# A change to a kernel

A Trainium2 kernel in Tile for eight cores. Each change is traced through the code before it is run; then its result is given, and at the end why.

## The inputs

From the reference program:

~~~python
kernel_name = 'mk_xattn_ffn_d1_seqx_r4_cf60b7'
~~~

The reference program's inputs, by name, type and shape, before any split over the cores:

~~~text
x: bfloat16 [16, 112, 256]
ctx_1024: bfloat16 [16, 375, 256]
L0_xattn_Wq: bfloat16 [256, 256]
L0_xattn_bq: bfloat16 [256]
L0_xattn_Wk: bfloat16 [256, 256]
L0_xattn_bk: bfloat16 [256]
L0_xattn_Wv: bfloat16 [256, 256]
L0_xattn_bv: bfloat16 [256]
L0_ffn_weight: bfloat16 [256, 256]
L0_ffn_gamma: bfloat16 [256]
L0_ffn_beta: bfloat16 [256]
~~~

## The kernel

This version passes the check below.

~~~python
import concourse.bass as bass
import concourse.tile as tile
from concourse import mybir
from concourse.libnrt import (
    PhysicalAddress,
    get_dma_mask_from_physical,
    logical_to_physical_core_id,
)
from concourse.masks import make_identity
F32 = mybir.dt.float32
BF = mybir.dt.bfloat16
HF = mybir.dt.float16
ALU = mybir.AluOpType
ACTF = mybir.ActivationFunctionType
AX = mybir.AxisListType
NB, S, D, T = 2, 112, 256, 375
TP, TC = 125, 3
EPS = 1e-5
ROUND = 1536.0
CORES = ("core_a", "core_b", "hbm")
def input_shard_spec():
    return {
        "x": (CORES, None, None),
        "ctx_1024": (CORES, None, None),
    }
def kernel(tc, ins, outs):
    nc = tc.nc
    x, ctx = ins["x"], ins["ctx_1024"]
    out = outs[0]
    pid = nc.sync.partition_id()
    with (
        tc.tile_pool(name="sb", bufs=1) as sb,
        tc.tile_pool(name="ptp", bufs=2, space=bass.MemoryType.PSUM) as ptp,
        tc.tile_pool(name="pmm", bufs=4, space=bass.MemoryType.PSUM) as pmm,
        tc.tile_pool(name="psm", bufs=2, space=bass.MemoryType.PSUM) as psm,
    ):
        xs = sb.tile([S, NB, D], BF, name="xs")
        nc.sync.dma_start(out=xs[:], in_=x.rearrange("b s d -> s b d"))
        wq = sb.tile([128, 2, D], BF, name="wq")
        nc.scalar.dma_start(out=wq[:], in_=ins["L0_xattn_Wq"].rearrange("(p c) d -> p c d", c=2))
        wk = sb.tile([128, 2, D], BF, name="wk")
        nc.sync.dma_start(out=wk[:], in_=ins["L0_xattn_Wk"].rearrange("(p c) d -> p c d", c=2))
        cx = []
        for b in range(NB):
            c = sb.tile([TP, TC, D], BF, name=f"cx{b}")
            (nc.scalar if b else nc.sync).dma_start(out=c[:], in_=ctx[b].rearrange("(p c) d -> p c d", c=TC))
            cx.append(c)
        wv = sb.tile([128, 2, D], BF, name="wv")
        nc.scalar.dma_start(out=wv[:], in_=ins["L0_xattn_Wv"].rearrange("(c p) d -> p c d", c=2))
        wf = sb.tile([128, 2, D], BF, name="wf")
        nc.sync.dma_start(out=wf[:], in_=ins["L0_ffn_weight"].rearrange("(c p) d -> p c d", c=2))
        bq = sb.tile([128, 2], BF, name="bq")
        nc.scalar.dma_start(out=bq[:], in_=ins["L0_xattn_bq"].rearrange("(p c) -> p c", c=2))
        gam = sb.tile([128, 2], BF, name="gam")
        nc.scalar.dma_start(out=gam[:], in_=ins["L0_ffn_gamma"].rearrange("(c p) -> p c", c=2), allow_slow_non_contiguous=True)
        bet = sb.tile([128, 2], BF, name="bet")
        nc.scalar.dma_start(out=bet[:], in_=ins["L0_ffn_beta"].rearrange("(c p) -> p c", c=2), allow_slow_non_contiguous=True)
        bv = sb.tile([S, D], BF, name="bv")
        nc.sync.dma_start(out=bv[:], in_=ins["L0_xattn_bv"][:].unsqueeze(0).broadcast_to([S, D]))
        idf = sb.tile([128, 128], F32, name="idf")
        make_identity(nc, idf[:])
        idb = sb.tile([128, 128], BF, name="idb")
        nc.gpsimd.tensor_copy(out=idb[:], in_=idf[:])
        idh = sb.tile([128, 128], HF, name="idh")
        nc.gpsimd.tensor_copy(out=idh[:], in_=idf[:])
        ones = sb.tile([128, 128], F32, name="ones")
        nc.gpsimd.memset(ones[:], 1.0)
        negr = sb.tile([128, S], HF, name="negr")
        nc.gpsimd.memset(negr[:], -ROUND)
        gamf = sb.tile([128, 2], F32, name="gamf")
        nc.gpsimd.tensor_copy(out=gamf[:], in_=gam[:])
        betf = sb.tile([128, 2], F32, name="betf")
        nc.gpsimd.tensor_copy(out=betf[:], in_=bet[:])
        def rstd(name, var, scale, bias):
            t = sb.tile([S, 1], F32, name=name + "l")
            nc.scalar.activation(out=t[:], in_=var, func=ACTF.Ln, scale=scale, bias=bias)
            r = sb.tile([S, 1], F32, name=name + "r")
            nc.scalar.activation(out=r[:], in_=t[:], func=ACTF.Exp, scale=-0.5)
            return r
        def norm(name, src, scale, bias):
            st = sb.tile([S, 6], F32, name=name + "st")
            nc.vector.bn_stats(out=st[:], in_=src)
            mv = sb.tile([S, 2], F32, name=name + "mv")
            nc.vector.bn_aggr(out=mv[:], in_=st[:])
            r = rstd(name + "v", mv[:, 1:2], scale, bias)
            z = sb.tile([S, D], HF, name=name + "z")
            nc.vector.tensor_scalar(out=z[:], in0=src, scalar1=mv[:, 0:1], scalar2=r[:], op0=ALU.subtract, op1=ALU.mult)
            return z
        pxT = ptp.tile([128, 2, NB, S], HF, name="tp")
        for b in range(NB):
            z = norm(f"n1{b}", xs[:, b], 1.0, EPS)
            for c in range(2):
                nc.tensor.transpose(pxT[:, c, b], z[:, c * 128:(c + 1) * 128], idh[:S, :S])
        xT = sb.tile([128, 2, NB * S], HF, name="xT")
        nc.vector.tensor_copy(out=xT[:], in_=pxT[:].rearrange("p c b s -> p c (b s)"))
        pM = pmm.tile([128, 2, D], F32, name="mm")
        for c in range(2):
            for k in range(2):
                nc.tensor.matmul(pM[:, c], wq[:, k, c * 128:(c + 1) * 128], wk[:, k], start=(k == 0), stop=(k == 1))
        M = sb.tile([128, 2, D], HF, name="M")
        nc.scalar.copy(out=M[:], in_=pM[:])
        pcb = psm.tile([128, 2], F32, name="sm")
        for c in range(2):
            for k in range(2):
                nc.tensor.matmul(pcb[:, c:c + 1], wk[:, k, c * 128:(c + 1) * 128], bq[:, k:k + 1], start=(k == 0), stop=(k == 1))
        cb = sb.tile([128, 2], F32, name="cb")
        nc.vector.tensor_copy(out=cb[:], in_=pcb[:])
        cT = []
        for b in range(NB):
            p = ptp.tile([128, 2, TC, 128], BF, name="tp")
            for k in range(2):
                for c in range(TC):
                    nc.tensor.transpose(p[:, k, c, :TP], cx[b][:, c, k * 128:(k + 1) * 128], idb[:TP, :TP])
            t = sb.tile([128, 2, TC, TP], HF, name=f"cT{b}")
            if b:
                nc.vector.tensor_copy(out=t[:], in_=p[:, :, :, :TP])
            else:
                nc.scalar.copy(out=t[:], in_=p[:, :, :, :TP])
            cT.append(t)
        pw = ptp.tile([128, 2, D], BF, name="tp")
        for k in range(2):
            for c in range(2):
                nc.tensor.transpose(pw[:, k, c * 128:(c + 1) * 128], wv[:, c, k * 128:(k + 1) * 128], idb[:])
        wvT = sb.tile([128, 2, D], HF, name="wvT")
        nc.scalar.copy(out=wvT[:], in_=pw[:])
        pq = pmm.tile([128, 2, NB * S], F32, name="mm")
        for c in range(2):
            for k in range(2):
                nc.tensor.matmul(pq[:, c], M[:, k, c * 128:(c + 1) * 128], xT[:, k], start=(k == 0), stop=(k == 1))
        qT = sb.tile([128, 2, NB * S], HF, name="qT")
        for c in range(2):
            nc.vector.tensor_scalar(out=qT[:, c], in0=pq[:, c], scalar1=cb[:, c:c + 1], scalar2=None, op0=ALU.add)
        xb = sb.tile([S, NB, D], F32, name="xb")
        for b in range(NB):
            nc.gpsimd.tensor_tensor(out=xb[:, b], in0=xs[:, b], in1=bv[:], op=ALU.add)
        P, rs = [], []
        for b in range(NB):
            ps = pmm.tile([S, T], F32, name="mm")
            for k in range(2):
                nc.tensor.matmul(ps[:], qT[:, k, b * S:(b + 1) * S], cT[b][:, k].rearrange("p c t -> p (c t)"), start=(k == 0), stop=(k == 1))
            nm = sb.tile([S, 1], F32, name=f"nm{b}")
            nc.vector.tensor_reduce(out=nm[:], in_=ps[:], axis=AX.X, op=ALU.max, negate=True)
            p = sb.tile([S, T], HF, name=f"P{b}")
            sm = sb.tile([S, 1], F32, name=f"smx{b}")
            nc.scalar.activation(out=p[:], in_=ps[:], func=ACTF.Exp, bias=nm[:], scale=1.0, accum_out=sm[:])
            r = sb.tile([S, 1], F32, name=f"rs{b}")
            nc.vector.reciprocal(out=r[:], in_=sm[:])
            P.append(p)
            rs.append(r)
        V = sb.tile([TP, NB * TC, D], HF, name="V")
        for j in range(3):
            pv = pmm.tile([TP, 2, D], F32, name="mm")
            for i in range(2):
                b, c = divmod(2 * j + i, TC)
                for k in range(2):
                    nc.tensor.matmul(pv[:, i], cT[b][:, k, c], wvT[:, k], start=(k == 0), stop=(k == 1))
            nc.scalar.copy(out=V[:, 2 * j:2 * j + 2], in_=pv[:])
        aw = sb.tile([128, 2 * D], BF, name="aw")
        asum = sb.tile([128, 1], F32, name="asum")
        nc.scalar.activation(out=aw[:], in_=wf[:].rearrange("p c d -> p (c d)"), func=ACTF.Abs, accum_out=asum[:])
        pd = psm.tile([128, 1], F32, name="sm")
        nc.tensor.matmul(pd[:], ones[:], asum[:], start=True, stop=True)
        dl = sb.tile([128, 2], F32, name="dl")
        nc.vector.tensor_scalar(out=dl[:, 0:1], in0=pd[:], scalar1=1.0 / (D * D), scalar2=0.7, op0=ALU.mult, op1=ALU.mult)
        nc.vector.tensor_scalar(out=dl[:, 1:2], in0=dl[:, 0:1], scalar1=-1.0, scalar2=None, op0=ALU.mult)
        neg = sb.tile([128, 2, D], HF, name="neg")
        nc.gpsimd.tensor_scalar(out=neg[:], in0=wf[:], scalar1=dl[:, 1:2], scalar2=None, op0=ALU.is_lt)
        pos = sb.tile([128, 2, D], HF, name="pos")
        nc.gpsimd.tensor_scalar(out=pos[:], in0=wf[:], scalar1=dl[:, 0:1], scalar2=None, op0=ALU.is_gt)
        tw = sb.tile([128, 2, D], HF, name="tw")
        nc.gpsimd.tensor_tensor(out=tw[:], in0=pos[:], in1=neg[:], op=ALU.subtract)
        ptw = ptp.tile([128, 2, D], HF, name="tp")
        for k in range(2):
            for c in range(2):
                nc.tensor.transpose(ptw[:, k, c * 128:(c + 1) * 128], tw[:, c, k * 128:(k + 1) * 128], idh[:])
        twT = sb.tile([128, 2, D], HF, name="twT")
        nc.scalar.copy(out=twT[:], in_=ptw[:])
        sums = sb.tile([128, 2], F32, name="sums")
        junk = sb.tile([128, 2, D], F32, name="junk")
        nc.vector.scalar_tensor_tensor(out=junk[:].rearrange("p c d -> p (c d)"), in0=wf[:].rearrange("p c d -> p (c d)"), scalar=1.0, in1=tw[:].rearrange("p c d -> p (c d)"), op0=ALU.mult, op1=ALU.mult, accum_out=sums[:, 0:1])
        nc.vector.scalar_tensor_tensor(out=junk[:].rearrange("p c d -> p (c d)"), in0=tw[:].rearrange("p c d -> p (c d)"), scalar=1.0, in1=tw[:].rearrange("p c d -> p (c d)"), op0=ALU.mult, op1=ALU.mult, accum_out=sums[:, 1:2])
        pal = psm.tile([128, 2], F32, name="sm")
        nc.tensor.matmul(pal[:], ones[:], sums[:], start=True, stop=True)
        al = sb.tile([128, 3], F32, name="al")
        nc.vector.tensor_scalar(out=al[:, 0:1], in0=pal[:, 1:2], scalar1=1.0, scalar2=None, op0=ALU.max)
        nc.vector.reciprocal(out=al[:, 1:2], in_=al[:, 0:1])
        nc.vector.tensor_tensor(out=al[:, 2:3], in0=al[:, 1:2], in1=pal[:, 0:1], op=ALU.mult)
        x1 = sb.tile([S, NB, D], F32, name="x1")
        pzT = ptp.tile([128, 2, NB, S], HF, name="tp")
        for b in range(NB):
            pP = ptp.tile([TP, TC, S], HF, name="tp")
            for c in range(TC):
                nc.tensor.transpose(pP[:, c], P[b][:, c * TP:(c + 1) * TP], idh[:S, :S])
            PT = sb.tile([TP, TC, S], HF, name=f"PT{b}")
            nc.vector.tensor_copy(out=PT[:], in_=pP[:])
            pa = pmm.tile([S, D], F32, name="mm")
            for c in range(TC):
                nc.tensor.matmul(pa[:], PT[:, c], V[:, b * TC + c], start=(c == 0), stop=(c == TC - 1))
            nc.vector.scalar_tensor_tensor(out=x1[:, b], in0=pa[:], scalar=rs[b][:], in1=xb[:, b], op0=ALU.mult, op1=ALU.add)
            z = norm(f"n2{b}", x1[:, b], 1.0 + EPS, EPS * EPS)
            for c in range(2):
                nc.tensor.transpose(pzT[:, c, b], z[:, c * 128:(c + 1) * 128], idh[:S, :S])
        zT = sb.tile([128, 2, NB * S], F32, name="zT")
        for c in range(2):
            nc.scalar.activation(out=zT[:, c], in_=pzT[:, c].rearrange("p b s -> p (b s)"), func=ACTF.Identity, bias=betf[:, c:c + 1], scale=gamf[:, c:c + 1])
        am = sb.tile([128, 1], F32, name="am")
        nc.vector.tensor_reduce(out=am[:], in_=zT[:], axis=AX.XY, op=ALU.max, apply_absolute_value=True)
        pam = psm.tile([1, 128], F32, name="sm")
        nc.tensor.transpose(pam[:], am[:], idf[:])
        m1 = sb.tile([1, 1], F32, name="m1")
        nc.vector.tensor_reduce(out=m1[:], in_=pam[:], axis=AX.X, op=ALU.max)
        mall = sb.tile([1, 8], F32, name="mall")
        x2 = sb.tile([S, NB, D], BF, name="x2")
        every = sb.tile([S, 8, NB * D], BF, name="every")
        with tc.collective(replica_groups=[list(range(8))], shared_outs=[mall[:], every[:]], sems=2) as cc:
            inc = cc.remote_dma_broadcast_einops(mall[:], m1[:], remote_sem=cc.sems[0], repeat="R p f -> S p (R f)")
            cc.wait_inc(cc.sems[0], inc, acquire=[mall[:]])
            pg = psm.tile([128, 8], F32, name="sm")
            nc.tensor.matmul(pg[:], ones[0:1, :], mall[:], start=True, stop=True)
            g = sb.tile([128, 4], F32, name="g")
            nc.vector.tensor_reduce(out=g[:, 0:1], in_=pg[:], axis=AX.X, op=ALU.max)
            nc.vector.tensor_scalar(out=g[:, 1:2], in0=g[:, 0:1], scalar1=1e-8, scalar2=1.0 / 127.0, op0=ALU.max, op1=ALU.mult)
            nc.vector.reciprocal(out=g[:, 2:3], in_=g[:, 1:2])
            nc.vector.tensor_tensor(out=g[:, 3:4], in0=g[:, 1:2], in1=al[:, 2:3], op=ALU.mult)
            q0 = sb.tile([128, 2, NB * S], HF, name="q0")
            nc.vector.tensor_scalar(out=q0[:], in0=zT[:], scalar1=g[:, 2:3], scalar2=ROUND, op0=ALU.mult, op1=ALU.add)
            q = sb.tile([128, 2, NB * S], HF, name="q")
            nc.vector.tensor_scalar(out=q[:], in0=q0[:], scalar1=ROUND + 127.0, scalar2=ROUND - 127.0, op0=ALU.min, op1=ALU.max)
            for b in range(NB):
                po = pmm.tile([S, D], F32, name="mm")
                for k in range(2):
                    nc.tensor.matmul(po[:], negr[:], twT[:, k], start=(k == 0), stop=False)
                for k in range(2):
                    nc.tensor.matmul(po[:], q[:, k, b * S:(b + 1) * S], twT[:, k], start=False, stop=(k == 1))
                nc.vector.scalar_tensor_tensor(out=x2[:, b], in0=po[:], scalar=g[:S, 3:4], in1=x1[:, b], op0=ALU.mult, op1=ALU.add)
            for arm in tc.SwitchCoreId([mybir.EngineType.Pool]):
                rank = arm.logical % 8
                base = arm.logical - rank
                dst = logical_to_physical_core_id(base, arm.node_id_4)
                pa_ = PhysicalAddress.from_phys(dst, node_id=arm.node_id_4)
                if rank == 0:
                    total = 0
                    for r in range(1, 8):
                        src = logical_to_physical_core_id(base + r, arm.node_id_4)
                        total += get_dma_mask_from_physical(src, dst).bit_count()
                    cc.wait_inc(cc.sems[1], total, acquire=[every[:]])
                else:
                    cc.remote_dma(
                        every[:, rank], x2[:].rearrange("p b d -> p (b d)"), remote_sem=cc.sems[1],
                        pid=pa_.pnc, routing_id=pa_.rid,
                        dma_engine_mask=get_dma_mask_from_physical(arm.pa.phys, dst),
                    )
        ov = out.rearrange("(r b) s d -> s r b d", r=8)
        nc.sync.dma_start(out=ov[:, 0], in_=x2[:], cond=(pid == 0))
        nc.sync.dma_start(out=ov[:, 1:8], in_=every[:, 1:8].rearrange("p r (b d) -> p r b d", b=NB), cond=(pid == 0))
~~~

## The check

Each version is built for the chip and then run in the instruction-level simulator with its race detector on. The run must end, and the outputs must be finite and agree with the reference within bounds. A version can fail by a data race, a semaphore race, a deadlock, NaN or inf, wrong values, a read of memory that it has not written, or a refusal by the build. The simulator fills memory that was never written with NaN and refuses most reads of bytes that still belong to an earlier tile. Tile gives a tile its slot at its first write; tiles of one tag take their slots in the order in which the code first writes them, while other ready work may be reordered; a deadlock over slots is found when the kernel is built.

## Change 1, to the kernel above

~~~diff
--- before.py
+++ after.py
@@ -6,250 +6,329 @@
     get_dma_mask_from_physical,
     logical_to_physical_core_id,
 )
-from concourse.masks import make_identity
 F32 = mybir.dt.float32
 BF = mybir.dt.bfloat16
 HF = mybir.dt.float16
 ALU = mybir.AluOpType
 ACTF = mybir.ActivationFunctionType
 AX = mybir.AxisListType
+ET = mybir.EngineType
 NB, S, D, T = 2, 112, 256, 375
 TP, TC = 125, 3
 EPS = 1e-5
 ROUND = 1536.0
 CORES = ("core_a", "core_b", "hbm")
+HALF = ((0, 56), (56, 112))
 def input_shard_spec():
     return {
         "x": (CORES, None, None),
         "ctx_1024": (CORES, None, None),
     }
 def kernel(tc, ins, outs):
+    with (
+        tc.tile_pool(name="sb", bufs=1) as sb,
+        tc.tile_pool(name="ptp", bufs=3, space=bass.MemoryType.PSUM) as ptp,
+        tc.tile_pool(name="pmm", bufs=4, space=bass.MemoryType.PSUM) as pmm,
+        tc.tile_pool(name="psm", bufs=1, space=bass.MemoryType.PSUM) as psm,
+        tc.manual_schedule(engines={ET.PE, ET.Activation, ET.DVE, ET.Pool, ET.SP}),
+    ):
+        body(tc, ins, outs[0], sb, ptp, pmm, psm)
+def body(tc, ins, out, sb, ptp, pmm, psm):
     nc = tc.nc
     x, ctx = ins["x"], ins["ctx_1024"]
-    out = outs[0]
-    pid = nc.sync.partition_id()
-    with (
-        tc.tile_pool(name="sb", bufs=1) as sb,
-        tc.tile_pool(name="ptp", bufs=2, space=bass.MemoryType.PSUM) as ptp,
-        tc.tile_pool(name="pmm", bufs=4, space=bass.MemoryType.PSUM) as pmm,
-        tc.tile_pool(name="psm", bufs=2, space=bass.MemoryType.PSUM) as psm,
-    ):
-        xs = sb.tile([S, NB, D], BF, name="xs")
-        nc.sync.dma_start(out=xs[:], in_=x.rearrange("b s d -> s b d"))
-        wq = sb.tile([128, 2, D], BF, name="wq")
-        nc.scalar.dma_start(out=wq[:], in_=ins["L0_xattn_Wq"].rearrange("(p c) d -> p c d", c=2))
-        wk = sb.tile([128, 2, D], BF, name="wk")
-        nc.sync.dma_start(out=wk[:], in_=ins["L0_xattn_Wk"].rearrange("(p c) d -> p c d", c=2))
-        cx = []
-        for b in range(NB):
-            c = sb.tile([TP, TC, D], BF, name=f"cx{b}")
-            (nc.scalar if b else nc.sync).dma_start(out=c[:], in_=ctx[b].rearrange("(p c) d -> p c d", c=TC))
-            cx.append(c)
-        wv = sb.tile([128, 2, D], BF, name="wv")
-        nc.scalar.dma_start(out=wv[:], in_=ins["L0_xattn_Wv"].rearrange("(c p) d -> p c d", c=2))
-        wf = sb.tile([128, 2, D], BF, name="wf")
-        nc.sync.dma_start(out=wf[:], in_=ins["L0_ffn_weight"].rearrange("(c p) d -> p c d", c=2))
-        bq = sb.tile([128, 2], BF, name="bq")
-        nc.scalar.dma_start(out=bq[:], in_=ins["L0_xattn_bq"].rearrange("(p c) -> p c", c=2))
-        gam = sb.tile([128, 2], BF, name="gam")
-        nc.scalar.dma_start(out=gam[:], in_=ins["L0_ffn_gamma"].rearrange("(c p) -> p c", c=2), allow_slow_non_contiguous=True)
-        bet = sb.tile([128, 2], BF, name="bet")
-        nc.scalar.dma_start(out=bet[:], in_=ins["L0_ffn_beta"].rearrange("(c p) -> p c", c=2), allow_slow_non_contiguous=True)
-        bv = sb.tile([S, D], BF, name="bv")
-        nc.sync.dma_start(out=bv[:], in_=ins["L0_xattn_bv"][:].unsqueeze(0).broadcast_to([S, D]))
-        idf = sb.tile([128, 128], F32, name="idf")
-        make_identity(nc, idf[:])
-        idb = sb.tile([128, 128], BF, name="idb")
-        nc.gpsimd.tensor_copy(out=idb[:], in_=idf[:])
-        idh = sb.tile([128, 128], HF, name="idh")
-        nc.gpsimd.tensor_copy(out=idh[:], in_=idf[:])
-        ones = sb.tile([128, 128], F32, name="ones")
-        nc.gpsimd.memset(ones[:], 1.0)
-        negr = sb.tile([128, S], HF, name="negr")
-        nc.gpsimd.memset(negr[:], -ROUND)
-        gamf = sb.tile([128, 2], F32, name="gamf")
-        nc.gpsimd.tensor_copy(out=gamf[:], in_=gam[:])
-        betf = sb.tile([128, 2], F32, name="betf")
-        nc.gpsimd.tensor_copy(out=betf[:], in_=bet[:])
-        def rstd(name, var, scale, bias):
-            t = sb.tile([S, 1], F32, name=name + "l")
-            nc.scalar.activation(out=t[:], in_=var, func=ACTF.Ln, scale=scale, bias=bias)
-            r = sb.tile([S, 1], F32, name=name + "r")
-            nc.scalar.activation(out=r[:], in_=t[:], func=ACTF.Exp, scale=-0.5)
-            return r
-        def norm(name, src, scale, bias):
-            st = sb.tile([S, 6], F32, name=name + "st")
-            nc.vector.bn_stats(out=st[:], in_=src)
-            mv = sb.tile([S, 2], F32, name=name + "mv")
-            nc.vector.bn_aggr(out=mv[:], in_=st[:])
-            r = rstd(name + "v", mv[:, 1:2], scale, bias)
-            z = sb.tile([S, D], HF, name=name + "z")
-            nc.vector.tensor_scalar(out=z[:], in0=src, scalar1=mv[:, 0:1], scalar2=r[:], op0=ALU.subtract, op1=ALU.mult)
-            return z
-        pxT = ptp.tile([128, 2, NB, S], HF, name="tp")
-        for b in range(NB):
-            z = norm(f"n1{b}", xs[:, b], 1.0, EPS)
-            for c in range(2):
-                nc.tensor.transpose(pxT[:, c, b], z[:, c * 128:(c + 1) * 128], idh[:S, :S])
-        xT = sb.tile([128, 2, NB * S], HF, name="xT")
-        nc.vector.tensor_copy(out=xT[:], in_=pxT[:].rearrange("p c b s -> p c (b s)"))
-        pM = pmm.tile([128, 2, D], F32, name="mm")
+    V, A, G, P, SP = nc.vector, nc.scalar, nc.gpsimd, nc.tensor, nc.sync
+    def st(shape, dt, name):
+        return sb.tile(shape, dt, name=name)
+    xs = st([S, NB, D], BF, "xs")
+    SP.dma_start(out=xs[:], in_=x.rearrange("b s d -> s b d"))
+    wq = st([128, 2, D], BF, "wq")
+    SP.dma_start(out=wq[:], in_=ins["L0_xattn_Wq"].rearrange("(p c) d -> p c d", c=2))
+    wk = st([128, 2, D], BF, "wk")
+    SP.dma_start(out=wk[:], in_=ins["L0_xattn_Wk"].rearrange("(p c) d -> p c d", c=2))
+    cx = [st([TP, TC, D], BF, f"cx{b}") for b in range(NB)]
+    SP.dma_start(out=cx[0][:], in_=ctx[0].rearrange("(p c) d -> p c d", c=TC))
+    bq = st([128, 2], BF, "bq")
+    SP.dma_start(out=bq[:], in_=ins["L0_xattn_bq"].rearrange("(p c) -> p c", c=2))
+    wv = st([128, 2, D], BF, "wv")
+    SP.dma_start(out=wv[:], in_=ins["L0_xattn_Wv"].rearrange("(c p) d -> p c d", c=2))
+    SP.dma_start(out=cx[1][:], in_=ctx[1].rearrange("(p c) d -> p c d", c=TC))
+    wf = st([128, 2, D], BF, "wf")
+    SP.dma_start(out=wf[:], in_=ins["L0_ffn_weight"].rearrange("(c p) d -> p c d", c=2))
+    rows = []
+    for n in ("L0_xattn_bv", "L0_ffn_gamma", "L0_ffn_beta"):
+        r = st([S, D], BF, n)
+        SP.dma_start(out=r[:], in_=ins[n][:].unsqueeze(0).broadcast_to([S, D]))
+        rows.append(r)
+    bv, gam, bet = rows
+    pid = SP.partition_id()
+    A.preload_act_table_set("natural_log_exp_and_others")
+    warm = st([128, 512], HF, "warm")
+    V.memset(warm[:], -ROUND)
+    negr = warm[:, :S]
+    idf = st([128, 128], F32, "idf")
+    V.memset(idf[:], 1.0)
+    G.affine_select(out=idf[:], in_=idf[:], compare_op=ALU.is_equal, fill=0.0, base=0, pattern=[[-1, 128]], channel_multiplier=1)
+    ones = st([128, 128], F32, "ones")
+    V.memset(ones[:], 1.0)
+    oneh = st([1, S], HF, "oneh")
+    V.memset(oneh[:], 1.0)
+    r127 = st([1, 128], F32, "r127")
+    V.memset(r127[:], 1.0 / 127.0)
+    mall = st([1, 9], F32, "mall")
+    V.memset(mall[:, 8:9], 1e-8)
+    cst = st([128, 2], F32, "cst")
+    V.memset(cst[:, 0:1], EPS)
+    V.memset(cst[:, 1:2], EPS * EPS)
+    idh = st([128, 128], HF, "idh")
+    V.tensor_copy(out=idh[:], in_=idf[:])
+    idb = st([128, 128], BF, "idb")
+    V.tensor_copy(out=idb[:], in_=idf[:])
+    def mm_tile(shape, dt=F32):
+        return pmm.tile(shape, dt, name="mm")
+    def tp_tile(shape, dt):
+        return ptp.tile(shape, dt, name="tp")
+    pwarm = mm_tile([128, 512])
+    for _ in range(6):
+        P.matmul(pwarm[:], warm[:, :128], warm[:], start=True, stop=True)
+    pM = [mm_tile([128, D]) for c in range(2)]
+    for c in range(2):
+        for k in range(2):
+            P.matmul(pM[c][:], wq[:, k, c * 128:(c + 1) * 128], wk[:, k], start=(k == 0), stop=(k == 1))
+    st1 = st([S, NB, 6], F32, "st1")
+    mv1 = st([S, NB, 2], F32, "mv1")
+    for b in range(NB):
+        V.bn_stats(out=st1[:, b], in_=xs[:, b])
+    for b in range(NB):
+        V.bn_aggr(out=mv1[:, b], in_=st1[:, b])
+    ln1 = st([S, NB], F32, "ln1")
+    A.activation(out=ln1[:], in_=mv1[:, :, 1], func=ACTF.Ln, scale=1.0, bias=cst[:S, 0:1])
+    r1 = st([S, NB], F32, "r1")
+    A.activation(out=r1[:], in_=ln1[:], func=ACTF.Exp, scale=-0.5)
+    M = [st([128, D], HF, f"M{c}") for c in range(2)]
+    for c in range(2):
+        A.copy(out=M[c][:], in_=pM[c][:])
+    xn = [st([S, D], HF, f"xn{b}") for b in range(NB)]
+    xT = [st([128, 2, S], HF, f"xT{b}") for b in range(NB)]
+    pxT = [tp_tile([128, 2, S], HF) for b in range(NB)]
+    for b in range(NB):
+        V.tensor_scalar(out=xn[b][:], in0=xs[:, b], scalar1=mv1[:, b, 0:1], scalar2=r1[:, b:b + 1], op0=ALU.subtract, op1=ALU.mult)
+    for b in range(NB):
+        for c in range(2):
+            P.transpose(pxT[b][:, c], xn[b][:, c * 128:(c + 1) * 128], idh[:S, :S])
+    A.copy(out=xT[0][:], in_=pxT[0][:])
+    V.tensor_copy(out=xT[1][:], in_=pxT[1][:])
+    cT = [[st([128, TC, TP], HF, f"cT{b}{k}") for k in range(2)] for b in range(NB)]
+    def ctxT(b):
+        p = tp_tile([128, 2, TC, 128], BF)
+        for k in range(2):
+            for c in range(TC):
+                P.transpose(p[:, k, c, :TP], cx[b][:, c, k * 128:(k + 1) * 128], idb[:TP, :TP])
+        return p
+    pc0 = ctxT(0)
+    psb = psm.tile([128, 512], F32, name="sm")
+    for k in range(2):
+        P.matmul(psb[0:1, 0:D], bq[:, k:k + 1], wk[:, k], start=(k == 0), stop=(k == 1))
+    V.tensor_copy(out=cT[0][0][:], in_=pc0[:, 0, :, :TP])
+    cb = st([1, D], HF, "cb")
+    A.copy(out=cb[:], in_=psb[0:1, 0:D])
+    A.copy(out=cT[0][1][:], in_=pc0[:, 1, :, :TP])
+    qT = [st([128, 2, S], HF, f"qT{b}") for b in range(NB)]
+    def queries(b):
+        pq = mm_tile([128, 2, S])
         for c in range(2):
             for k in range(2):
-                nc.tensor.matmul(pM[:, c], wq[:, k, c * 128:(c + 1) * 128], wk[:, k], start=(k == 0), stop=(k == 1))
-        M = sb.tile([128, 2, D], HF, name="M")
-        nc.scalar.copy(out=M[:], in_=pM[:])
-        pcb = psm.tile([128, 2], F32, name="sm")
+                P.matmul(pq[:, c], M[k][:, c * 128:(c + 1) * 128], xT[b][:, k], start=(k == 0), stop=False)
+            P.matmul(pq[:, c], cb[:, c * 128:(c + 1) * 128], oneh[:], start=False, stop=True)
+        if b:
+            A.copy(out=qT[b][:], in_=pq[:])
+        else:
+            V.tensor_copy(out=qT[b][:], in_=pq[:])
+    queries(0)
+    queries(1)
+    pc1 = ctxT(1)
+    V.tensor_copy(out=cT[1][0][:], in_=pc1[:, 0, :, :TP])
+    V.tensor_copy(out=cT[1][1][:], in_=pc1[:, 1, :, :TP])
+    pr = [st([S, T], HF, f"P{b}") for b in range(NB)]
+    nm = st([S, NB], F32, "nm")
+    sm = st([S, NB], F32, "smx")
+    rs = st([S, NB], F32, "rs")
+    def scores(b):
+        ps = mm_tile([S, T])
+        for k in range(2):
+            P.matmul(ps[:], qT[b][:, k], cT[b][k][:].rearrange("p c t -> p (c t)"), start=(k == 0), stop=(k == 1))
+        V.tensor_reduce(out=nm[:, b:b + 1], in_=ps[:], axis=AX.X, op=ALU.max, negate=True)
+        return ps
+    def softmax(b, ps):
+        A.activation(out=pr[b][:], in_=ps[:], func=ACTF.Exp, bias=nm[:, b:b + 1], scale=1.0, accum_out=sm[:, b:b + 1])
+    ps0 = scores(0)
+    pw = tp_tile([128, 2, D], BF)
+    for k in range(2):
         for c in range(2):
+            P.transpose(pw[:, k, c * 128:(c + 1) * 128], wv[:, c, k * 128:(k + 1) * 128], idb[:])
+    wvT = st([128, 2, D], HF, "wvT")
+    A.copy(out=wvT[:], in_=pw[:])
+    softmax(0, ps0)
+    ps1 = scores(1)
+    vv = [[st([TP, D], HF, f"v{b}{c}") if c == 2 else None for c in range(TC)] for b in range(NB)]
+    v01 = [st([TP, 2, D], HF, f"v01{b}") for b in range(NB)]
+    def vmm(b, cs):
+        pv = mm_tile([TP, len(cs), D])
+        for i, c in enumerate(cs):
             for k in range(2):
-                nc.tensor.matmul(pcb[:, c:c + 1], wk[:, k, c * 128:(c + 1) * 128], bq[:, k:k + 1], start=(k == 0), stop=(k == 1))
-        cb = sb.tile([128, 2], F32, name="cb")
-        nc.vector.tensor_copy(out=cb[:], in_=pcb[:])
-        cT = []
-        for b in range(NB):
-            p = ptp.tile([128, 2, TC, 128], BF, name="tp")
-            for k in range(2):
-                for c in range(TC):
-                    nc.tensor.transpose(p[:, k, c, :TP], cx[b][:, c, k * 128:(k + 1) * 128], idb[:TP, :TP])
-            t = sb.tile([128, 2, TC, TP], HF, name=f"cT{b}")
-            if b:
-                nc.vector.tensor_copy(out=t[:], in_=p[:, :, :, :TP])
-            else:
-                nc.scalar.copy(out=t[:], in_=p[:, :, :, :TP])
-            cT.append(t)
-        pw = ptp.tile([128, 2, D], BF, name="tp")
+                P.matmul(pv[:, i], cT[b][k][:, c], wvT[:, k], start=(k == 0), stop=(k == 1))
+        return pv
+    def vchunk(b, c):
+        return vv[b][2][:] if c == 2 else v01[b][:, c]
+    xb = st([S, NB, D], F32, "xb")
+    for b in range(NB):
+        G.tensor_tensor(out=xb[:, b], in0=xs[:, b], in1=bv[:], op=ALU.add)
+    pvA = vmm(0, (0, 1))
+    A.copy(out=v01[0][:], in_=pvA[:])
+    softmax(1, ps1)
+    pvB = vmm(0, (2,))
+    V.tensor_copy(out=vv[0][2][:], in_=pvB[:, 0])
+    def probsT(b):
+        pP = tp_tile([TP, TC, S], HF)
+        for c in range(TC):
+            P.transpose(pP[:, c], pr[b][:, c * TP:(c + 1) * TP], idh[:S, :S])
+        return pP
+    PT = [st([TP, TC, S], HF, f"PT{b}") for b in range(NB)]
+    pP0 = probsT(0)
+    V.tensor_copy(out=PT[0][:], in_=pP0[:])
+    V.reciprocal(out=rs[:, 0:1], in_=sm[:, 0:1])
+    def attend(b):
+        pa = mm_tile([S, D])
+        for c in range(TC):
+            P.matmul(pa[:], PT[b][:, c], vchunk(b, c), start=(c == 0), stop=(c == TC - 1))
+        return pa
+    pvC = vmm(1, (0, 1))
+    pvD = vmm(1, (2,))
+    pa0 = attend(0)
+    V.tensor_copy(out=vv[1][2][:], in_=pvD[:, 0])
+    A.copy(out=v01[1][:], in_=pvC[:])
+    pP1 = probsT(1)
+    A.copy(out=PT[1][:], in_=pP1[:])
+    V.reciprocal(out=rs[:, 1:2], in_=sm[:, 1:2])
+    x1 = st([S, NB, D], F32, "x1")
+    st2 = st([S, NB, 6], F32, "st2")
+    mv2 = st([S, NB, 2], F32, "mv2")
+    ln2 = st([S, NB], F32, "ln2")
+    r2 = st([S, NB], F32, "r2")
+    t1 = st([S, NB, D], F32, "t1")
+    y = [st([S, D], HF, f"y{b}") for b in range(NB)]
+    am = st([S, NB], HF, "am")
+    def resid(b, pa):
+        V.scalar_tensor_tensor(out=x1[:, b], in0=pa[:], scalar=rs[:, b:b + 1], in1=xb[:, b], op0=ALU.mult, op1=ALU.add)
+        V.bn_stats(out=st2[:, b], in_=x1[:, b])
+    def rstd(b):
+        V.bn_aggr(out=mv2[:, b], in_=st2[:, b])
+        A.activation(out=ln2[:, b:b + 1], in_=mv2[:, b, 1:2], func=ACTF.Ln, scale=1.0 + EPS, bias=cst[:S, 1:2])
+        A.activation(out=r2[:, b:b + 1], in_=ln2[:, b:b + 1], func=ACTF.Exp, scale=-0.5)
+    def cent(b, eng):
+        eng.scalar_tensor_tensor(out=t1[:, b], in0=x1[:, b], scalar=mv2[:, b, 0:1], in1=gam[:], op0=ALU.subtract, op1=ALU.mult)
+    pyT = [tp_tile([128, 2, S], HF) for b in range(NB)]
+    yT = [st([128, 2, S], HF, f"yT{b}") for b in range(NB)]
+    def norm(b):
+        V.scalar_tensor_tensor(out=y[b][:], in0=t1[:, b], scalar=r2[:, b:b + 1], in1=bet[:], op0=ALU.mult, op1=ALU.add)
+    def absmax(b):
+        V.tensor_reduce(out=am[:, b:b + 1], in_=y[b][:], axis=AX.X, op=ALU.max, apply_absolute_value=True)
+    aw = st([128, 2 * D], BF, "aw")
+    asum = st([128, 1], F32, "asum")
+    A.activation(out=aw[:], in_=wf[:].rearrange("p c d -> p (c d)"), func=ACTF.Abs, accum_out=asum[:])
+    P.matmul(psb[:, 256:257], ones[:], asum[:], start=True, stop=True)
+    dl = st([128, 2], F32, "dl")
+    V.tensor_scalar(out=dl[:, 0:1], in0=psb[:, 256:257], scalar1=1.0 / (D * D), scalar2=0.7, op0=ALU.mult, op1=ALU.mult)
+    V.tensor_scalar(out=dl[:, 1:2], in0=dl[:, 0:1], scalar1=-1.0, scalar2=None, op0=ALU.mult)
+    neg = st([128, 2, D], HF, "neg")
+    pos = st([128, 2, D], HF, "pos")
+    tw = st([128, 2, D], HF, "tw")
+    V.tensor_scalar(out=pos[:], in0=wf[:], scalar1=dl[:, 0:1], scalar2=None, op0=ALU.is_gt)
+    V.tensor_scalar(out=neg[:], in0=wf[:], scalar1=dl[:, 1:2], scalar2=None, op0=ALU.is_lt)
+    G.tensor_tensor(out=tw[:], in0=pos[:], in1=neg[:], op=ALU.subtract)
+    resid(0, pa0)
+    rstd(0)
+    cent(0, G)
+    pa1 = attend(1)
+    resid(1, pa1)
+    norm(0)
+    for c in range(2):
+        P.transpose(pyT[0][:, c], y[0][:, c * 128:(c + 1) * 128], idh[:S, :S])
+    rstd(1)
+    cent(1, V)
+    absmax(0)
+    norm(1)
+    absmax(1)
+    P.transpose(psb[0:1, 260:260 + S // 2].bitcast(HF), am[:, 0:1], idh[:S, :S])
+    P.transpose(psb[0:1, 260 + S // 2:260 + S].bitcast(HF), am[:, 1:2], idh[:S, :S])
+    m1 = st([1, 1], F32, "m1")
+    V.tensor_reduce(out=m1[:], in_=psb[0:1, 260:260 + S].bitcast(HF), axis=AX.X, op=ALU.max)
+    x2 = st([S, NB, D], BF, "x2")
+    every = st([S, NB, 8, D], BF, "every")
+    with tc.collective(replica_groups=[list(range(8))], shared_outs=[mall[:, 0:8], every[:]], sems=5) as cc:
+        inc = cc.remote_dma_broadcast_einops(mall[:, 0:8], m1[:], remote_sem=cc.sems[0], repeat="R p f -> S p (R f)")
+        cc.wait_inc(cc.sems[0], inc, acquire=[mall[:]])
+        for c in range(2):
+            P.transpose(pyT[1][:, c], y[1][:, c * 128:(c + 1) * 128], idh[:S, :S])
+        A.copy(out=yT[0][:], in_=pyT[0][:])
+        A.copy(out=yT[1][:], in_=pyT[1][:])
+        ptw = tp_tile([128, 2, D], HF)
         for k in range(2):
             for c in range(2):
-                nc.tensor.transpose(pw[:, k, c * 128:(c + 1) * 128], wv[:, c, k * 128:(k + 1) * 128], idb[:])
-        wvT = sb.tile([128, 2, D], HF, name="wvT")
-        nc.scalar.copy(out=wvT[:], in_=pw[:])
-        pq = pmm.tile([128, 2, NB * S], F32, name="mm")
-        for c in range(2):
+                P.transpose(ptw[:, k, c * 128:(c + 1) * 128], tw[:, c, k * 128:(k + 1) * 128], idh[:])
+        twT = st([128, 2, D], HF, "twT")
+        A.copy(out=twT[:], in_=ptw[:])
+        po = [mm_tile([S, D]) for b in range(NB)]
+        for b in range(NB):
             for k in range(2):
-                nc.tensor.matmul(pq[:, c], M[:, k, c * 128:(c + 1) * 128], xT[:, k], start=(k == 0), stop=(k == 1))
-        qT = sb.tile([128, 2, NB * S], HF, name="qT")
-        for c in range(2):
-            nc.vector.tensor_scalar(out=qT[:, c], in0=pq[:, c], scalar1=cb[:, c:c + 1], scalar2=None, op0=ALU.add)
-        xb = sb.tile([S, NB, D], F32, name="xb")
+                P.matmul(po[b][:], negr, twT[:, k], start=(k == 0), stop=False)
+        sums = st([128, 2], F32, "sums")
+        junk = st([128, 2 * D], BF, "junk")
+        wf1 = wf[:].rearrange("p c d -> p (c d)")
+        tw1 = tw[:].rearrange("p c d -> p (c d)")
+        V.scalar_tensor_tensor(out=junk[:], in0=wf1, scalar=1.0, in1=tw1, op0=ALU.mult, op1=ALU.mult, accum_out=sums[:, 0:1])
+        A.activation(out=aw[:], in_=tw1, func=ACTF.Abs, accum_out=sums[:, 1:2])
+        P.matmul(psb[:, 256:258], ones[:], sums[:], start=True, stop=True)
+        al = st([128, 3], F32, "al")
+        V.tensor_scalar(out=al[:, 0:1], in0=psb[:, 257:258], scalar1=1.0, scalar2=None, op0=ALU.max)
+        V.reciprocal(out=al[:, 1:2], in_=al[:, 0:1])
+        V.tensor_tensor(out=al[:, 2:3], in0=al[:, 1:2], in1=psb[:, 256:257], op=ALU.mult)
+        P.matmul(psb[:, 400:409], r127[:], mall[:], start=True, stop=True)
+        g = st([128, 2], F32, "g")
+        V.tensor_reduce(out=g[:, 0:1], in_=psb[:, 400:409], axis=AX.X, op=ALU.max)
+        q0 = [st([128, 2, S], HF, f"q0{b}") for b in range(NB)]
+        q = [st([128, 2, S], HF, f"q{b}") for b in range(NB)]
         for b in range(NB):
-            nc.gpsimd.tensor_tensor(out=xb[:, b], in0=xs[:, b], in1=bv[:], op=ALU.add)
-        P, rs = [], []
+            V.tensor_scalar(out=q0[b][:], in0=yT[b][:], scalar1=g[:, 0:1], scalar2=ROUND, op0=ALU.divide, op1=ALU.add)
+            V.tensor_scalar(out=q[b][:], in0=q0[b][:], scalar1=ROUND + 127.0, scalar2=ROUND - 127.0, op0=ALU.min, op1=ALU.max)
+            if b == 0:
+                V.tensor_tensor(out=g[:, 1:2], in0=g[:, 0:1], in1=al[:, 2:3], op=ALU.mult)
+            for k in range(2):
+                P.matmul(po[b][:], q[b][:, k], twT[:, k], start=False, stop=(k == 1))
         for b in range(NB):
-            ps = pmm.tile([S, T], F32, name="mm")
-            for k in range(2):
-                nc.tensor.matmul(ps[:], qT[:, k, b * S:(b + 1) * S], cT[b][:, k].rearrange("p c t -> p (c t)"), start=(k == 0), stop=(k == 1))
-            nm = sb.tile([S, 1], F32, name=f"nm{b}")
-            nc.vector.tensor_reduce(out=nm[:], in_=ps[:], axis=AX.X, op=ALU.max, negate=True)
-            p = sb.tile([S, T], HF, name=f"P{b}")
-            sm = sb.tile([S, 1], F32, name=f"smx{b}")
-            nc.scalar.activation(out=p[:], in_=ps[:], func=ACTF.Exp, bias=nm[:], scale=1.0, accum_out=sm[:])
-            r = sb.tile([S, 1], F32, name=f"rs{b}")
-            nc.vector.reciprocal(out=r[:], in_=sm[:])
-            P.append(p)
-            rs.append(r)
-        V = sb.tile([TP, NB * TC, D], HF, name="V")
-        for j in range(3):
-            pv = pmm.tile([TP, 2, D], F32, name="mm")
-            for i in range(2):
-                b, c = divmod(2 * j + i, TC)
-                for k in range(2):
-                    nc.tensor.matmul(pv[:, i], cT[b][:, k, c], wvT[:, k], start=(k == 0), stop=(k == 1))
-            nc.scalar.copy(out=V[:, 2 * j:2 * j + 2], in_=pv[:])
-        aw = sb.tile([128, 2 * D], BF, name="aw")
-        asum = sb.tile([128, 1], F32, name="asum")
-        nc.scalar.activation(out=aw[:], in_=wf[:].rearrange("p c d -> p (c d)"), func=ACTF.Abs, accum_out=asum[:])
-        pd = psm.tile([128, 1], F32, name="sm")
-        nc.tensor.matmul(pd[:], ones[:], asum[:], start=True, stop=True)
-        dl = sb.tile([128, 2], F32, name="dl")
-        nc.vector.tensor_scalar(out=dl[:, 0:1], in0=pd[:], scalar1=1.0 / (D * D), scalar2=0.7, op0=ALU.mult, op1=ALU.mult)
-        nc.vector.tensor_scalar(out=dl[:, 1:2], in0=dl[:, 0:1], scalar1=-1.0, scalar2=None, op0=ALU.mult)
-        neg = sb.tile([128, 2, D], HF, name="neg")
-        nc.gpsimd.tensor_scalar(out=neg[:], in0=wf[:], scalar1=dl[:, 1:2], scalar2=None, op0=ALU.is_lt)
-        pos = sb.tile([128, 2, D], HF, name="pos")
-        nc.gpsimd.tensor_scalar(out=pos[:], in0=wf[:], scalar1=dl[:, 0:1], scalar2=None, op0=ALU.is_gt)
-        tw = sb.tile([128, 2, D], HF, name="tw")
-        nc.gpsimd.tensor_tensor(out=tw[:], in0=pos[:], in1=neg[:], op=ALU.subtract)
-        ptw = ptp.tile([128, 2, D], HF, name="tp")
-        for k in range(2):
-            for c in range(2):
-                nc.tensor.transpose(ptw[:, k, c * 128:(c + 1) * 128], tw[:, c, k * 128:(k + 1) * 128], idh[:])
-        twT = sb.tile([128, 2, D], HF, name="twT")
-        nc.scalar.copy(out=twT[:], in_=ptw[:])
-        sums = sb.tile([128, 2], F32, name="sums")
-        junk = sb.tile([128, 2, D], F32, name="junk")
-        nc.vector.scalar_tensor_tensor(out=junk[:].rearrange("p c d -> p (c d)"), in0=wf[:].rearrange("p c d -> p (c d)"), scalar=1.0, in1=tw[:].rearrange("p c d -> p (c d)"), op0=ALU.mult, op1=ALU.mult, accum_out=sums[:, 0:1])
-        nc.vector.scalar_tensor_tensor(out=junk[:].rearrange("p c d -> p (c d)"), in0=tw[:].rearrange("p c d -> p (c d)"), scalar=1.0, in1=tw[:].rearrange("p c d -> p (c d)"), op0=ALU.mult, op1=ALU.mult, accum_out=sums[:, 1:2])
-        pal = psm.tile([128, 2], F32, name="sm")
-        nc.tensor.matmul(pal[:], ones[:], sums[:], start=True, stop=True)
-        al = sb.tile([128, 3], F32, name="al")
-        nc.vector.tensor_scalar(out=al[:, 0:1], in0=pal[:, 1:2], scalar1=1.0, scalar2=None, op0=ALU.max)
-        nc.vector.reciprocal(out=al[:, 1:2], in_=al[:, 0:1])
-        nc.vector.tensor_tensor(out=al[:, 2:3], in0=al[:, 1:2], in1=pal[:, 0:1], op=ALU.mult)
-        x1 = sb.tile([S, NB, D], F32, name="x1")
-        pzT = ptp.tile([128, 2, NB, S], HF, name="tp")
-        for b in range(NB):
-            pP = ptp.tile([TP, TC, S], HF, name="tp")
-            for c in range(TC):
-                nc.tensor.transpose(pP[:, c], P[b][:, c * TP:(c + 1) * TP], idh[:S, :S])
-            PT = sb.tile([TP, TC, S], HF, name=f"PT{b}")
-            nc.vector.tensor_copy(out=PT[:], in_=pP[:])
-            pa = pmm.tile([S, D], F32, name="mm")
-            for c in range(TC):
-                nc.tensor.matmul(pa[:], PT[:, c], V[:, b * TC + c], start=(c == 0), stop=(c == TC - 1))
-            nc.vector.scalar_tensor_tensor(out=x1[:, b], in0=pa[:], scalar=rs[b][:], in1=xb[:, b], op0=ALU.mult, op1=ALU.add)
-            z = norm(f"n2{b}", x1[:, b], 1.0 + EPS, EPS * EPS)
-            for c in range(2):
-                nc.tensor.transpose(pzT[:, c, b], z[:, c * 128:(c + 1) * 128], idh[:S, :S])
-        zT = sb.tile([128, 2, NB * S], F32, name="zT")
-        for c in range(2):
-            nc.scalar.activation(out=zT[:, c], in_=pzT[:, c].rearrange("p b s -> p (b s)"), func=ACTF.Identity, bias=betf[:, c:c + 1], scale=gamf[:, c:c + 1])
-        am = sb.tile([128, 1], F32, name="am")
-        nc.vector.tensor_reduce(out=am[:], in_=zT[:], axis=AX.XY, op=ALU.max, apply_absolute_value=True)
-        pam = psm.tile([1, 128], F32, name="sm")
-        nc.tensor.transpose(pam[:], am[:], idf[:])
-        m1 = sb.tile([1, 1], F32, name="m1")
-        nc.vector.tensor_reduce(out=m1[:], in_=pam[:], axis=AX.X, op=ALU.max)
-        mall = sb.tile([1, 8], F32, name="mall")
-        x2 = sb.tile([S, NB, D], BF, name="x2")
-        every = sb.tile([S, 8, NB * D], BF, name="every")
-        with tc.collective(replica_groups=[list(range(8))], shared_outs=[mall[:], every[:]], sems=2) as cc:
-            inc = cc.remote_dma_broadcast_einops(mall[:], m1[:], remote_sem=cc.sems[0], repeat="R p f -> S p (R f)")
-            cc.wait_inc(cc.sems[0], inc, acquire=[mall[:]])
-            pg = psm.tile([128, 8], F32, name="sm")
-            nc.tensor.matmul(pg[:], ones[0:1, :], mall[:], start=True, stop=True)
-            g = sb.tile([128, 4], F32, name="g")
-            nc.vector.tensor_reduce(out=g[:, 0:1], in_=pg[:], axis=AX.X, op=ALU.max)
-            nc.vector.tensor_scalar(out=g[:, 1:2], in0=g[:, 0:1], scalar1=1e-8, scalar2=1.0 / 127.0, op0=ALU.max, op1=ALU.mult)
-            nc.vector.reciprocal(out=g[:, 2:3], in_=g[:, 1:2])
-            nc.vector.tensor_tensor(out=g[:, 3:4], in0=g[:, 1:2], in1=al[:, 2:3], op=ALU.mult)
-            q0 = sb.tile([128, 2, NB * S], HF, name="q0")
-            nc.vector.tensor_scalar(out=q0[:], in0=zT[:], scalar1=g[:, 2:3], scalar2=ROUND, op0=ALU.mult, op1=ALU.add)
-            q = sb.tile([128, 2, NB * S], HF, name="q")
-            nc.vector.tensor_scalar(out=q[:], in0=q0[:], scalar1=ROUND + 127.0, scalar2=ROUND - 127.0, op0=ALU.min, op1=ALU.max)
-            for b in range(NB):
-                po = pmm.tile([S, D], F32, name="mm")
-                for k in range(2):
-                    nc.tensor.matmul(po[:], negr[:], twT[:, k], start=(k == 0), stop=False)
-                for k in range(2):
-                    nc.tensor.matmul(po[:], q[:, k, b * S:(b + 1) * S], twT[:, k], start=False, stop=(k == 1))
-                nc.vector.scalar_tensor_tensor(out=x2[:, b], in0=po[:], scalar=g[:S, 3:4], in1=x1[:, b], op0=ALU.mult, op1=ALU.add)
-            for arm in tc.SwitchCoreId([mybir.EngineType.Pool]):
-                rank = arm.logical % 8
-                base = arm.logical - rank
-                dst = logical_to_physical_core_id(base, arm.node_id_4)
-                pa_ = PhysicalAddress.from_phys(dst, node_id=arm.node_id_4)
-                if rank == 0:
-                    total = 0
-                    for r in range(1, 8):
-                        src = logical_to_physical_core_id(base + r, arm.node_id_4)
-                        total += get_dma_mask_from_physical(src, dst).bit_count()
-                    cc.wait_inc(cc.sems[1], total, acquire=[every[:]])
-                else:
+            V.scalar_tensor_tensor(out=x2[:, b], in0=po[b][:], scalar=g[:S, 1:2], in1=x1[:, b], op0=ALU.mult, op1=ALU.add)
+        for arm in tc.SwitchCoreId([ET.Pool]):
+            rank = arm.logical % 8
+            base = arm.logical - rank
+            dst = logical_to_physical_core_id(base, arm.node_id_4)
+            pa_ = PhysicalAddress.from_phys(dst, node_id=arm.node_id_4)
+            if rank == 0:
+                total = 0
+                for r in range(1, 8):
+                    src = logical_to_physical_core_id(base + r, arm.node_id_4)
+                    total += get_dma_mask_from_physical(src, dst).bit_count()
+                for j in range(4):
+                    b, (lo, hi) = j // 2, HALF[j % 2]
+                    cc.wait_inc(cc.sems[1 + j], total, acquire=[every[lo:hi, b]])
+            else:
+                for j in range(4):
+                    b, (lo, hi) = j // 2, HALF[j % 2]
                     cc.remote_dma(
-                        every[:, rank], x2[:].rearrange("p b d -> p (b d)"), remote_sem=cc.sems[1],
+                        every[lo:hi, b, rank], x2[lo:hi, b], remote_sem=cc.sems[1 + j],
                         pid=pa_.pnc, routing_id=pa_.rid,
                         dma_engine_mask=get_dma_mask_from_physical(arm.pa.phys, dst),
                     )
-        ov = out.rearrange("(r b) s d -> s r b d", r=8)
-        nc.sync.dma_start(out=ov[:, 0], in_=x2[:], cond=(pid == 0))
-        nc.sync.dma_start(out=ov[:, 1:8], in_=every[:, 1:8].rearrange("p r (b d) -> p r b d", b=NB), cond=(pid == 0))
+    ov = out.rearrange("(r b) s d -> s b r d", r=8)
+    SP.dma_start(out=ov[:, :, 0], in_=x2[:], cond=(pid == 0))
+    for j in range(4):
+        b, (lo, hi) = j // 2, HALF[j % 2]
+        SP.dma_start(out=ov[lo:hi, b, 1:8], in_=every[lo:hi, b, 1:8], cond=(pid == 0))
~~~

### Trace

**Step 1. Hunks in order.**
- The header drops `make_identity` and adds `ET` and `HALF`.
- The pools become `ptp` 3, `pmm` 4, `psm` 1, with `tc.manual_schedule` over five engines.
- All loads move to SP. `gam` and `bet` become broadcast rows [112,256].
- Constants: `warm`/`negr`, `idf` by `affine_select`, `oneh`, `r127`, `mall` [1,9], `cst`.
- Six warm matmuls are added. `pM` splits into two tiles and the query bias enters through a K=1 matmul.
- V is regrouped into pairs and singles. Norm 2 is applied in row layout, giving `y`, then transposed.
- The small PSUM results share one bank, `psb`.
- Inside the collective: five semaphores, divide by `g`, and four transfers per sender. The stores split into a local one and four remote ones.

**Step 2. PSUM space.** 3 + 4 + 1 = 8 banks. The largest `tp` tile is 2·3·128·2 = 1536 B, `pwarm` is 2048 B, and `psb` is 2048 B. Every tile fits one bank.

**Step 3. Can the `tp` slots block?** First writes run pxT0, pxT1, pc0, pc1, pw, pP0, pP1, pyT0, pyT1, ptw. With three slots:
- pc1 needs pxT0 read: `A.copy(out=xT[0]...)`, earlier in code.
- pw needs pxT1, pP0 needs pc0 and pP1 needs pc1, each copied out earlier.
- pyT0 needs pw: the `wvT` copy.
- pyT1 needs pP0: the `PT[0]` copy. It does not need pyT0, which is read only inside the collective.
- ptw needs pP1: the `PT[1]` copy.

Every release precedes its need in program order, so engines held to code order make no cycle.

**Step 4. Can the `mm` slots block?** The order is pwarm, pM0, pM1, pq0 | pq1, ps0, ps1, pvA | pvB, pvC, pvD, pa0 | pa1, po0, po1.
- pq1 takes pwarm's slot, which has no reader and is free after the sixth matmul.
- ps0 and ps1 follow the M copies. pvA follows the `qT[0]` copy and pvB the `qT[1]` copy.
- pvC needs softmax(0). pvD needs at most the `v01[0]` copy of pvA, which sits on ScalarE ahead of softmax(1), and pvA needs only earlier work.
- pa0 needs at most the `v01[0]` and `vv[0][2]` copies, and pa1 at most softmax(1) besides.
- po0 needs the `v01[1]` copy, and po1 the `vv[1][2]` copy.

All of these appear before the first write concerned.

**Step 5. Does one `psb` group destroy another?** The Trainium skill's PSUM page says a `first_mm` matmul clears bits across the bank, not data, in the written quadrants. The uses are columns 0–255, 256, 260–371 (two halves of 56 words, 112 fp16 each), 256–257, and 400–408. Every group is complete before the next starts:
- `cb` is read before the `asum` matmul, and `dl` before the transposes.
- `m1` is read before the sums matmul, and `al` before the `r127` matmul.

The fp16 transposes begin on a word and have even length 112, the form the same page says lands each element at its own address. Different-engine accesses to the bank are ordered by Tile's bank tracking.

**Step 6. Accumulation in `pq` and `po`.** For c=0, `pq` takes k=0 start, k=1, then the `cb` matmul with stop; only then does c=1 start in that bank. The open `po[0]` and `po[1]` groups hold separate banks, and the intervening starts target `psb`. Their later `start=False` matmuls therefore add to −1536·sum(tw) as intended.

**Step 7. Algebra.**
- `psb[0:1, 0:D]` is bqᵀ·wk, the old `pcb` as a row. Times `oneh` it adds to each query column.
- `M[k][:, c*128:...]` is the old `M[:, k, ...]`.
- Token order (chunk c, row t) matches between the columns of `pr` and `vchunk`.
- `t1` = (x1−mean)·gam and `y` = t1·r2+bet is the old affine, without the fp16 rounding of z but with fp16 rounding of y. That moves some values by one quantization level near ties, about the error already present.
- `am` is fp16, but it holds maxima of fp16 values, so it loses nothing.
- `r127` times [eight maxima, 1e-8], then max, equals max(amax,1e-8)/127.
- The sum of |tw| equals the sum of tw².

**Step 8. Identity.** `idf` is 1 everywhere, and `affine_select` keeps p−f = 0 and fills 0 elsewhere. `idh` and `idb` are copied after it. `warm` is wholly written with −1536, and the warm products reach about 3.0e8, finite in fp32.

**Step 9. Is `mall` read before it is written?** Columns 0–7 arrive by broadcast and column 8 by `V.memset(mall[:, 8:9], 1e-8)`. The matmul follows `cc.wait_inc(cc.sems[0], inc, acquire=[mall[:]])`. The peers' writes do not overlap the memset. Acquiring nine columns against eight shared is wider than the landing region, but column 8 is local and already written. The Trainium skill does not say what the builder demands of an acquire.

**Step 10. Semaphores of the gather.** `sems=5` covers indices 0 to 4. Transfer j=0 is (b 0, rows 0–55) on sem 1, j=1 is (0, 56–111) on sem 2, and j=3 is (1, 56–111) on sem 4. Seven senders each post their mask's bit count, so each sem has exactly one wait for `total`, with no second stream filling it. Might 56 rows post fewer than 112? The DMA page says all SWDGE engines post whatever the shape. Increment details of `remote_dma` are not printed, and the formula stays per transfer.

**Step 11. Output.** `ov[lo:hi, b, 1:8]` is [56,7,256], as is `every[lo:hi, b, 1:8]`. Those seven rank columns are the ones written remotely; column 0 is never read. `ov[:, :, 0]` matches `x2` [112,2,256]. Rows land at r·2+b, as before.

**Step 12. Engine legality.** GpSimd touches no PSUM: `xb`, `tw` and `cent(0, G)` are all in SBUF. Each VectorE instruction has at most one PSUM tensor input; in `al[:, 2:3]` the other is SBUF. Paired inputs all start at partition 0. The sums accumulate in fp32, and only a max lands in fp16. What remains open is whether the builder takes `scalar_tensor_tensor` on GpSimd and `divide`, on which the Trainium skill does not say.

**Step 13. Cross-core order.** Pool's queue runs `tw`, `cent(0)`, broadcast, wait, switch. Each core sends before it waits, and nothing before the send depends on a peer's data.

**Step 14. Weighing.** No fault was met. The riskiest new access is the four-way gather into `every`, closed by one semaphore per piece, `cc.wait_inc(cc.sems[1 + j], total, acquire=[every[lo:hi, b]])`. The remaining risk is a build refusal or unseen transfer counts, so a pass is expected.

Verdict before the run: it passes the check (chance of passing: 75 in 100).

### Result

The version was refused by the build.

~~~text
ValueError: I-337: Engine Pool is invalid for TensorScalarPtr instruction. Must be DVE. A scalar_tensor_tensor runs only on the Vector engine (DVE), and the compiler refuses the program. Use nc.vector.scalar_tensor_tensor
~~~

## Trying a fix

The build refuses an instruction because Pool was asked to run scalar_tensor_tensor, which the message admits only on DVE. Change 1 brings this about with `cent(0, G)`: inside `cent`, `eng.scalar_tensor_tensor(out=t1[:, b], ...)` subtracts `mv2[:, b, 0:1]` and multiplies by `gam[:]`, and `G` is `nc.gpsimd`. Step 12 left exactly this question open. The message gives no line, but every other scalar_tensor_tensor is called on `V`: those in `resid`, `norm`, `sums` and `x2`, and `cent(1, V)`. The remaining `G` calls are `affine_select` and `tensor_tensor`, so there is no second printed place. The repair can give batch 0 the same instruction on an engine that accepts it. Passing `V` at the call does so, with the operands, the rounding and the output unchanged; splitting it into two Pool instructions would also do, with a larger patch.

~~~diff
--- before.py
+++ after.py
@@ -248,5 +248,5 @@
     resid(0, pa0)
     rstd(0)
-    cent(0, G)
+    cent(0, V)
     pa1 = attend(1)
     resid(1, pa1)
~~~

Both `cent` calls now name the engine the message requires. On VectorE the new call follows `bn_aggr` of batch 0 and precedes `resid(1, pa1)`; its inputs `x1`, `mv2` and `gam` need only earlier work, so no wait cycle forms, and no tile is added. All operands lie in SBUF from partition 0. The build stopped early, so the `divide`, the acquire of `mall[:]` and the increments of the 56-row transfers are still untested and carry most of the risk. Chance of passing: 72 in 100.

The patched version stopped with an error in the simulator.

~~~text
concourse.bass_interp.WorkerFailure: Worker process crashed during simulation: 1 (exit code 1), 2 (exit code 1), 3 (exit code 1), 4 (exit code 1), 5 (exit code 1), 6 (exit code 1), 7 (exit code 1), 8 (exit code 1)
Worker 1 raised NotImplementedError: DVE TensorScalarPtr wait:S[DVE_88]>=50 out=[dt.float16@q00_394_set:[[224, 128], [1, 224]]] in=[dt.float16@yT0_317_set:[[224, 128], [1, 224]], dt.float32@g_392_set:[[2, 128], [1, 1]], 1536] op0=AluOpType.divide reverse0=False op1=AluOpType.add reverse1=False apply_transpose=False is_tensor_scalar_addr=False is_scalar_tensor_tensor=False is_tensor_tensor_scan=False negate_second_output=False  update:S[DVE_88]++1 layer=timed_kernel: divide has no VectorE implementation on trn2 (neuron-cc rejects it); use GpSimd
(The other workers' errors are in this exception's `raised`, and on stderr.)
~~~

### A second try, on top of the first

The first cause held: the build now completes and the simulator runs, so the Pool refusal is gone and a second fault that it hid shows. Worker 1 stops because `divide` has no VectorE implementation on trn2. Its operands name the line: `out` is `q00`, the inputs are `yT0` and `g`, and 1536 is `ROUND`, so it is `V.tensor_scalar(out=q0[b][:], ..., op0=ALU.divide, op1=ALU.add)` at b=0. Change 1 wrote it in place of a reciprocal and a multiply. All eight workers exit with code 1; only this error is printed, and the others likely match it. The loop repeats the line at b=1, and no other line divides. The repair must supply 1/g and multiply by it. A third column of `g`, filled by `V.reciprocal`, restores the earlier passing form and keeps the work on VectorE.

~~~diff
--- before.py
+++ after.py
@@ -294,10 +294,11 @@
         V.tensor_tensor(out=al[:, 2:3], in0=al[:, 1:2], in1=psb[:, 256:257], op=ALU.mult)
         P.matmul(psb[:, 400:409], r127[:], mall[:], start=True, stop=True)
-        g = st([128, 2], F32, "g")
+        g = st([128, 3], F32, "g")
         V.tensor_reduce(out=g[:, 0:1], in_=psb[:, 400:409], axis=AX.X, op=ALU.max)
+        V.reciprocal(out=g[:, 2:3], in_=g[:, 0:1])
         q0 = [st([128, 2, S], HF, f"q0{b}") for b in range(NB)]
         q = [st([128, 2, S], HF, f"q{b}") for b in range(NB)]
         for b in range(NB):
-            V.tensor_scalar(out=q0[b][:], in0=yT[b][:], scalar1=g[:, 0:1], scalar2=ROUND, op0=ALU.divide, op1=ALU.add)
+            V.tensor_scalar(out=q0[b][:], in0=yT[b][:], scalar1=g[:, 2:3], scalar2=ROUND, op0=ALU.mult, op1=ALU.add)
             V.tensor_scalar(out=q[b][:], in0=q0[b][:], scalar1=ROUND + 127.0, scalar2=ROUND - 127.0, op0=ALU.min, op1=ALU.max)
             if b == 0:
~~~

The patched line multiplies by a reciprocal, as the passing kernel did, for both batches. Column 2 is written before its use, and `g[:, 0:1]` stays positive because of the 1e-8 column, so the reciprocal is finite. The third column adds 4 bytes per partition. Values near ties may round one level away from the divide, as before. The gather of 56-row pieces, their increments and the final comparison have not been reached and remain the main risk. Chance of passing: 80 in 100.

The patched version passed the check.

The run confirms both mends together: the first try alone had already passed the build, and the reciprocal form then passed the simulator. The patched version was not run on a chip. The patch cures both faults and adds no barrier; the centering of batch 0 only joins VectorE's own order, ahead of `resid(1, pa1)`. It gives up Pool's share of batch 0's centering and the single-instruction divide. Two Pool instructions for the centering are another way to mend the first fault; that was not run.

## Why change 1 failed

Two rules decide the case, and both come from the messages. A `scalar_tensor_tensor` runs only on the Vector engine, and `divide` has no implementation there on trn2. The kernel before the change kept both: it called every `scalar_tensor_tensor` on `nc.vector`, and it quantized with `nc.vector.reciprocal` followed by `op0=ALU.mult`. The build's refusal hid the second fault until `cent(0, V)` let the simulator run.

On a chip. The build refuses this version, so no program exists and nothing reaches a chip.

The trace in hindsight. Step 12 went wrong. It reached the right line, listing `cent(0, G)` among the Pool work, but tested only memory: "all in SBUF". It then left open whether the builder takes `scalar_tensor_tensor` on GpSimd and `divide`. Both doubts proved to be faults, yet step 14 wrote "No fault was met" and the forecast stayed at 75.

The printed code gave a warning for each. Apart from what `make_identity` issues, the `nc.gpsimd` calls in the kernel before the change are `tensor_copy`, `memset`, `tensor_tensor` and `tensor_scalar`, and no instruction there uses `ALU.divide`. Two pairs of engine and operation that the passing kernel never showed deserved far more weight than a closing remark. Step 7 checked the algebra of the scale without asking whether VectorE can divide.

Step 10 says "each sem has exactly one wait". `cc.wait_inc` by default only declares the count; later accesses to the acquired buffers wait. Step 13 likewise lists a "wait" in Pool's queue that is not executed there. Neither changes the verdict. The four-way gather, which step 14 called the riskiest new access, passed in the patched version.

To carry over. When a change passes an engine as a parameter, moves an instruction or brings in a new ALU operation, check that the engine accepts that opcode and that operation as well as the operands' memory; `scalar_tensor_tensor` must stay on `nc.vector`, and on trn2 `nc.vector` cannot take `ALU.divide`.
